# A change to a kernel

A Trainium2 kernel in raw Bass. Each change is traced through the code before it is run; then its result is given, and at the end why.

## The inputs

From the reference program:

~~~python
kernel_name = 'mk_seq_preln_d2_jaxref_r8_5fc204'
~~~

The reference program's inputs, by name, type and shape:

~~~text
L0_attn_x: float32 [16, 512, 128]
L0_attn_in_proj_w: bfloat16 [512, 128]
L0_attn_out_proj_w: bfloat16 [128, 256]
L0_attn_conv_w: bfloat16 [256, 1, 4]
L0_attn_conv_b: bfloat16 [256]
L0_attn_dt_proj_w: bfloat16 [256, 64]
L0_attn_dt_proj_b: bfloat16 [256]
L0_attn_x_proj_w: bfloat16 [96, 256]
L0_attn_A_log: bfloat16 [256, 16]
L0_attn_D_skip: bfloat16 [256]
L0_ffn_Wg: float32 [128, 8]
L0_ffn_bg: float32 [8]
L0_ffn_W1: float32 [8, 128, 128]
L0_ffn_b1: float32 [8, 128]
L0_ffn_W2: float32 [8, 128, 128]
L0_ffn_b2: float32 [8, 128]
L1_attn_gamma: float32 [128]
L1_attn_w_qkv: float32 [128, 3072]
L1_attn_w_out: float32 [1024, 128]
L1_ffn_Wr: float32 [48, 128]
L1_ffn_W1: float32 [48, 4, 128, 128]
L1_ffn_b1: float32 [48, 4, 128]
L1_ffn_W2: float32 [48, 4, 128, 32]
L1_ffn_b2: float32 [48, 4, 32]
~~~

## The kernel

This version passes the check below. Parts that the changes do not touch are left out, as marked.

~~~python
from contextlib import ExitStack
import numpy as np
import concourse.bass as bass
from concourse import mybir
F32 = mybir.dt.float32
F32R = mybir.dt.float32r
BF16 = mybir.dt.bfloat16
I32 = mybir.dt.int32
U32 = mybir.dt.uint32
I16 = mybir.dt.int16
U16 = mybir.dt.uint16
ALU = mybir.AluOpType
ACT = mybir.ActivationFunctionType
AX = mybir.AxisListType
P = 128
SEQ = 512
BATCH = 16
TPB = SEQ // P
NTILE = BATCH * TPB
# ... lines 20 to 29 left out
NE1 = 48
ROW = P + NE1
V_STEPS_B = 42
SEG = 4
CAP = 3 * TOKENS // (2 * NE1)
HALF = TOKENS // 2
SCORE_PARTS = 2
def constants(nc, ctx, prefix, specs, cst):
    tiles = {name: ctx.enter_context(nc.sbuf_tensor(prefix + name, shape, dt)) for name, shape, dt, _ in specs}
    loads = [(tiles[name][tuple([slice(None)] * len(shape))], cst[key]) for name, shape, dt, key in specs]
    return tiles, loads
ATTENTION_CONSTANTS = (
    ("w_q", [P, HEADS * DH], F32, "w_q"), ("w_k", [P, HEADS * DH], F32, "w_k"), ("w_v", [P, HEADS * DH], F32, "w_v"),
    ("w_o", [P, HEADS * DH // P, P], F32, "w_o"), ("gamma", [P, 1], F32, "gamma"), ("w_r", [P, NE1], F32, "w_r"),
    ("ident", [P, P], F32, "ident_f"))
CHOICE_CONSTANTS = (
# ... lines 46 to 49 left out
    ("fresh", [P, 8, NTILE], BF16, "fresh"),
    ("code", [P, 16, 8], I16, "code"),
    ("part", [P, 1], F32, "part"),
    ("tile_no", [P, NTILE, 8], BF16, "tile_no"),
    ("e_mask", [P, 2, 8], F32, "e_mask"),
    ("place", [P, 2 * 16, P], BF16, "place"),
    ("b1", [P, NE1, SEG], F32, "e_b1"),
    ("b2", [P, NE1], F32, "e_b2"))
def mamba_and_experts(nc, c, cst, x_all, decay_home, hc_home, NB):
    x_dram = c["x"].rearrange("(t p) d -> p t d", p=P)
    with ExitStack() as ctx:
        def sb(name, shape, dt):
            return ctx.enter_context(nc.sbuf_tensor("a_" + name, shape, dt))
        def pb(name, shape, dt=F32):
            return ctx.enter_context(nc.psum_tensor("a_" + name, shape, dt))
        def sem(name):
            return ctx.enter_context(nc.semaphore("a_" + name))
# ... lines 67 to 131 left out
        first = sb("first", [P, TPB], F32)
# ... lines 133 to 218 left out
        def wide_row(t):
            return t.unsqueeze(2).to_broadcast([P, TPB, P])
# ... lines 221 to 224 left out
        def _(sp):
            sp.dma_start(x_all[:, 0:TPB, :], x_dram[:, 0:TPB, :]).then_inc(loaded, 16)
            for dst, src in loads:
                sp.dma_start(dst, src).then_inc(loaded, 16)
            sp.dma_start(x_all[:, TPB:, :], x_dram[:, TPB:, :]).then_inc(x_loaded, 16)
            def c_rows(s, par):
                sp.wait_ge(proj_out, s + 1)
                sp.sem_inc(sp_go, 1)
                wait(sp, c_loaded[3], 16 * s)
                sp.sem_inc(sp_go, 1)
                sp.dma_start(bc_rows, proj[RANK + NST:RANK + 2 * NST, par, :]).then_inc(c_stored, 16)
                sp.wait_ge(c_stored, 16 * (s + 1))
                sp.sem_inc(sp_go, 1)
                for k in range(4):
                    wait(sp, hc_made, (s - 1) * NST + (k + 1) * CH)
                    sp.sem_inc(sp_go, 1)
                    sp.dma_start(c_row[:, k * CH:(k + 1) * CH, :],
                                 bc_rows[k * CH:(k + 1) * CH, :].partition_broadcast(P)).then_inc(c_loaded[k], 16)
            c_rows(0, 0)
            for dst, src in c["later"][0]:
                sp.dma_start(dst, src).then_inc(c["later"][1], 16)
            c_rows(1, 1)
            with sp.Fori(2, NB, 2) as s:
# ... lines 248 to 250 left out
        def _(pool):
# ... lines 252 to 257 left out
            def normalise(s):
# ... lines 259 to 266 left out
                pool.tensor_tensor(xn[:, :, :], centred[:, :, :], wide_row(rstd[:, :]), ALU.mult).then_inc(normed, 1)
            def half_series(s):
                pool.wait_ge(soft_done, 5 * s + 4)
                pool.tensor_tensor(ser[:, :, :], ser[:, :, :], ex[:, :, :], ALU.mult).then_inc(ser_done, 1)
# ... lines 271 to 275 left out
            def dus(s, par):
# ... lines 277 to 279 left out
                pool.tensor_tensor(du[:, par, :, :], delta[:, par, :, :], u[:, :, :], ALU.mult).then_inc(du_done, 1)
            def gate(s):
                pool.wait_ge(sig_done, 2 * s + 2)
                wait(pool, yg_done, s)
                pool.tensor_tensor(gz[:, :, :], z[:, :, :], sig_z[:, :, :], ALU.mult).then_inc(gz_done, 1)
            def hcs(s, n):
# ... lines 286 to 289 left out
                pool.tensor_tensor(hc[:, n % 2, :, :], h[:, n % 4, :, :],
                                   c_row[:, n, :].unsqueeze(1).to_broadcast([P, 2, SEQ]),
                                   ALU.mult).then_inc(hc_made, 1)
            def gated(m):
# ... lines 294 to 296 left out
                pool.tensor_tensor(yg[:, :, :], yt[:, :, :], gz[:, :, :], ALU.mult).then_inc(yg_done, 1)
# ... lines 298 to 300 left out
            def mix_normalise(m):
# ... lines 302 to 309 left out
                pool.tensor_tensor(xf[:, :, :], centred[:, :, :], wide_row(mix_rstd[:, :]),
                                   ALU.mult).then_inc(mix_normed, 1)
# ... lines 312 to 336 left out
            with nc.Fori(2, NB - 2, 2, engines=(mybir.EngineType.Pool,), hint_back_edge=True) as i:
# ... lines 338 to 346 left out
        def _(act):
# ... lines 348 to 351 left out
            def norm_flip(s):
                act.wait_ge(flipped, s + 1)
                act.activation(xn_t[:, :], turn_bf[:, 0:SEQ], ACT.Copy).then_inc(flip_out, 1)
            def x_copy(s):
                act.wait_ge(in_made, 3 * s + 1)
                act.activation(x_pad[:, :, TAPS - 1:], wide[:, :, :], ACT.Copy).then_inc(in_out, 1)
            def conv_copy(s):
                act.wait_ge(in_made, 3 * s + 2)
                act.activation(conv[:, :, :], wide[:, :, :], ACT.Copy).then_inc(in_out, 1)
# ... lines 361 to 366 left out
            def z_copy(s):
                act.wait_ge(in_made, 3 * s + 3)
                wait(act, gz_done, s)
                act.activation(z[:, :, :], wide[:, :, :], ACT.Copy).then_inc(in_out, 1)
# ... lines 371 to 377 left out
            def proj_copy(s, par):
# ... lines 379 to 381 left out
                act.activation(proj[:, par, :], wide[:, 0, :], ACT.Copy).then_inc(proj_out, 1)
            def dt_copy(s):
                act.wait_ge(dted, s + 1)
                wait(act, delta_done, s)
                act.activation(dt_raw[:, :, :], wide[:, :, :], ACT.Copy).then_inc(dt_out, 1)
# ... lines 387 to 398 left out
            def soft_half(s):
                act.wait_ge(soft_done, 5 * s + 3)
                wait(act, lp_done, s)
                act.activation(ser[:, :, :], ex[:, :, :], ACT.Copy, scale=-0.5, bias=1.0).then_inc(soft_done, 1)
# ... lines 403 to 413 left out
            def y_copy(m):
                act.wait_ge(y_added, (m + 1) * NST)
                wait(act, yt_done, m)
                act.activation(yb[:, :, :], y_ps[:, :, :], ACT.Copy).then_inc(y_out, 1)
            def skip_part(s):
                act.wait_ge(u_done, s + 1)
                wait(act, yt_done, s)
                for k in range(2):
                    ins = act.activation(ud[:, k, :], u[:, k, :], ACT.Copy, scale=scal[:, 12 + k:13 + k])
                ins.then_inc(ud_done, 1)
            def mix_copy(m):
                act.wait_ge(mixed, m + 1)
                wait(act, x1_done, m)
                act.activation(mix[:, :, :], s_ps[:, :].rearrange("p (t d) -> p t d", d=P), ACT.Copy).then_inc(mix_out, 1)
            def xf_copy(m):
                act.wait_ge(xf_flipped, m + 1)
                wait(act, upped, m * NE0)
                act.activation(xf_s[:, :], s_ps[:, :], ACT.Copy).then_inc(xf_out, 1)
            def choice_copies(m):
                act.wait_ge(chose_t, m + 1)
                wait(act, upped, m * NE0)
                act.activation(choice_s[:, :], s_ps[:, :], ACT.Copy).then_inc(choice_out, 1)
                act.activation(mask_s[:, :], s_ps[:, :], ACT.Copy).then_inc(choice_out, 1)
            def gelus(m, *experts):
                for e in experts:
                    act.wait_ge(upped, m * NE0 + e + 1)
                    wait(act, downed, m * NE0 + e - 1)
                    act.activation(act_h[:, e % 2, :], up_bank[e % 2], ACT.Gelu, bias=b1[:, e:e + 1]).then_inc(gelued, 1)
# ... lines 442 to 495 left out
            with nc.Fori(2, NB - 2, 2, engines=(mybir.EngineType.Activation,), hint_back_edge=True) as i:
# ... lines 497 to 507 left out
        def _(dve):
            dve.wait_ge(loaded, 16 * (NLOAD + 1))
            dve.wait_ge(prepared, 6)
            dve.tensor_scalar(a_neg[:, :, :], a_exp[:, :, :], -1.0, None, ALU.mult).then_inc(v_const, 1)
# ... lines 512 to 516 left out
            for k in range(2 * TAPS):
                dve.tensor_scalar(conv_d[:, k, :], ident_b[:, :], scal[:, k:k + 1], None, ALU.mult).then_inc(v_const, 1)
            dve.wait_ge(v_const, 5 + 2 * TAPS)
            def sums(s):
                wait(dve, normed, s)
                dve.sem_inc(v_go, 1)
# ... lines 523 to 526 left out
                dve.sem_inc(v_go, 1)
# ... lines 528 to 530 left out
            def silu(s):
# ... lines 532 to 534 left out
                dve.tensor_tensor(u[:, :, :], xc[:, :, :], sig_x[:, :, :], ALU.mult).then_inc(u_done, 1)
# ... lines 536 to 545 left out
            def mix_stat(m):
                dve.wait_ge(x1_done, m + 1)
                wait(dve, mix_normed, m)
                dve.sem_inc(v_go, 1)
# ... lines 550 to 553 left out
                dve.sem_inc(v_go, 1)
# ... lines 555 to 557 left out
            def choose(m):
                def per_tile(t):
                    return t.unsqueeze(2).to_broadcast([P, TPB, NE0])
                def per_expert(t):
                    return t.unsqueeze(1).to_broadcast([P, TPB, NE0])
# ... lines 563 to 569 left out
                dve.tensor_tensor(gate_rank, gate_top, per_expert(rank8[:, :]), ALU.mult).then_inc(choosing, 1)
# ... lines 571 to 573 left out
                dve.tensor_tensor(gate_one, gate_rank, per_tile(first[:, :]), ALU.is_equal).then_inc(choosing, 1)
                dve.wait_ge(choosing, m * 7 + 7)
                dve.tensor_copy(choice[:, :, 0:NE0], gate_one)
                dve.tensor_scalar(choice[:, :, MASK_ROW:MASK_ROW + NE0], gate_one, -1.0, SHUT,
                                  ALU.add, ALU.mult).then_inc(chosen, 1)
# ... lines 579 to 582 left out
            def scan(s, n, par):
# ... lines 584 to 587 left out
                dve.tensor_tensor(drive[:, :, :], du[:, par, :, :], b_ps[:, :].unsqueeze(1).to_broadcast([P, 2, SEQ]),
                                  ALU.mult).then_inc(drove, 1)
# ... lines 590 to 592 left out
                dve.tensor_tensor_scan(h[:, n % 4, :, :].rearrange("p a b -> p (a b)"),
                                       decay[:, n % 4, :, :].rearrange("p a b -> p (a b)"),
                                       drive[:, :, :].rearrange("p a b -> p (a b)"),
                                       0.0, ALU.mult, ALU.add).then_inc(scanned, 1)
# ... lines 597 to 617 left out
            with nc.Fori(2, NB - 2, 2, engines=(mybir.EngineType.DVE,), hint_back_edge=True) as i:
# ... lines 619 to 628 left out
        def _(pe):
# ... lines 630 to 761 left out
            with nc.Fori(2, NB - 2, 2, engines=(mybir.EngineType.PE,), hint_back_edge=True) as i:
# ... lines 763 to 775 left out
def attention(nc, c, w, loaded, x_all, keys, logits_all, run_max, NB):
    with ExitStack() as ctx:
        def sb(name, shape, dt=F32):
            return ctx.enter_context(nc.sbuf_tensor("b_" + name, shape, dt))
        def pb(name, shape, dt=F32):
            return ctx.enter_context(nc.psum_tensor("b_" + name, shape, dt))
        def sem(name):
            return ctx.enter_context(nc.semaphore("b_" + name))
# ... lines 784 to 808 left out
        number = sb("number", [P, TPB, NE1], I32)
        high = sb("high", [P, NE1])
# ... lines 811 to 861 left out
        NU = NPAIR * TPB
        AT_PROJECT, AT_ROW_FLIP, AT_LOGITS, AT_FLIP = 2, 6, 10, 26
        AT_ROW_STATS, AT_ROW_NORM = 3, 5
        AT_KEYS = {11: 0, 12: 1, 13: 2}
        AT_NORM = {14: 0, 16: 1, 18: 2, 20: 3, 22: 4}
        out_t = c["out"].rearrange("(t p) d -> p t d", p=P)
        rows_t = c["rows"].rearrange("(t p) d -> p t d", p=P)
        block = ctx.enter_context(nc.Block())
        @block.sync
# ... lines 871 to 877 stand in the diff
                sp.wait_ge(row_normed, i + 1)
                sp.dma_start(rows_t[:, bass.ds(i * TPB, TPB), 0:P], xl[:, :, :]).then_inc(row_stored, 16)
            sp.wait_ge(x3_stored, 16 * NB)
            sp.wait_ge(row_stored, 16 * NB)
        @block.gpsimd
        def _(pool):
# ... lines 884 to 896 left out
            def even(i, g):
                pool.wait_ge(inverted, i * NU + g + 1)
                pool.sem_inc(go, 1)
                for h in range(2):
                    pool.tensor_scalar(probs[:, g % 4, h, :], probs[:, g % 4, h, :], inv[:, g % 4, h:h + 1], None,
                                       ALU.mult).then_inc(evened, 1)
# ... lines 903 to 909 left out
                        root(norm_sums, norm_root, i + 1, i * 2 + 2)
                    if more and AT_NORM.get(g) == 2:
                        length(i + 1)
            root(norm_sums, norm_root, 0, 1)
            length(0)
# ... lines 915 to 921 stand in the diff
        @block.scalar
        def _(act):
            act.wait_ge(loaded, 16 * len(ATTENTION_CONSTANTS))
            act.wait_ge(v_prepared, 1)
            def norm_flip(n):
                act.wait_ge(flipped, n + 1)
                act.wait_ge(v_made, n * NPAIR) if not isinstance(n, int) or n else None
                act.activation(xn_t[:, :], m_ps[:, :], ACT.Copy, scale=gain[:, 0:1]).then_inc(flip_out, 1)
# ... lines 930 to 934 left out
            def turn_half(i, g, first):
                act.wait_ge(turned, i * NU + g + 1)
                act.wait_ge(summed, i * NU + g - 3) if not first or g >= 4 else None
                act.activation(probs_t[:, g % 4, 0, :, :], pt_ps[:, 0, :, :], ACT.Copy).then_inc(turn_out_act, 1)
            def o_copy(i, j):
# ... lines 940 to 942 left out
                act.activation(o_t[:, j, :], o_ps[:, :], ACT.Copy).then_inc(o_out, 1)
            def row_flip(i):
                act.wait_ge(row_flipped, i + 1)
                act.activation(xl_t[:, :], m_ps[:, :], ACT.Copy).then_inc(row_flip_out, 1)
            def sequence(i, first, more):
                for g in range(NU):
# ... lines 949 to 954 stand in the diff
                    else:
                        turn_half(i, g, first)
                    if g % 4 == 1:
                        if g > 1:
# ... lines 959 to 966 stand in the diff
            for g in range(2):
# ... lines 968 to 974 stand in the diff
            row_flip(NB - 1)
        @block.vector
        def _(dve):
            dve.wait_ge(loaded, 16 * len(ATTENTION_CONSTANTS))
            dve.wait_ge(prepared, 4)
# ... lines 980 to 982 left out
            def bn_stats(n, made):
                dve.sem_inc(go, 1)
# ... lines 985 to 987 left out
            def bn_aggr(n, made, sums_made):
                dve.wait_ge(made, n + 1)
                dve.sem_inc(go, 1)
# ... lines 991 to 993 left out
            def norm_step(n, k):
# ... lines 995 to 998 left out
                if k == 2:
                    dve.wait_ge(norm_root, n + 1)
                    dve.tensor_tensor(sq_norm[:, :], moments[:, :, 1], rstd[:, :], ALU.mult).then_inc(sq_step, 1)
                    dve.wait_ge(sq_step, 2 * n + 1)
                    dve.tensor_tensor(sq_norm[:, :], sq_norm[:, :], rstd[:, :], ALU.mult).then_inc(sq_step, 1)
                    dve.wait_ge(sq_step, 2 * n + 2)
                    dve.tensor_scalar(sq_norm[:, :], sq_norm[:, :], float(P), 0.0, ALU.mult,
                                      ALU.max).then_inc(sq_made, 1)
                if k == 3:
# ... lines 1008 to 1012 left out
                    dve.scalar_tensor_tensor(xscale[:, :], xscale[:, :], float(P) ** 0.5, rstd[:, :],
                                             ALU.mult, ALU.mult).then_inc(scale_made, 1)
                if k == 4:
                    dve.wait_ge(scale_made, n + 1)
                    for t in range(TPB):
                        ins = dve.tensor_scalar(xn[:, t, :], tiles(n)[:, t, :], moments[:, t, 0:1],
                                                xscale[:, t:t + 1], ALU.subtract, ALU.mult)
                    ins.then_inc(normed, 1)
            def q_copy(n, j, first=False):
                dve.wait_ge(q_made, n * NPAIR + j + 1)
                dve.wait_ge(scored, n * NU + 4 * j - 4) if not first or j >= 2 else None
                dve.tensor_scalar(q_t[:, j % 2, :], m_ps[:, :], DH ** -0.5, None, ALU.mult).then_inc(q_out, 1)
# ... lines 1025 to 1035 left out
            def invert(n, g):
                dve.wait_ge(exped, n * NU + g + 1)
                dve.reciprocal(inv[:, g % 4, :], sums[:, g % 2, :]).then_inc(inverted, 1)
# ... lines 1039 to 1050 left out
            def row_norm(i):
                dve.wait_ge(row_root, i + 1)
                dve.wait_ge(row_stored, i * 16) if not isinstance(i, int) or i else None
                for t in range(TPB):
                    ins = dve.tensor_scalar(xl[:, t, 0:P], tiles(i)[:, t, :], moments[:, t, 0:1],
                                            rstd[:, t:t + 1], ALU.subtract, ALU.mult)
                ins.then_inc(row_normed, 1)
            def logit_copy(i):
                dve.wait_ge(logits_made, i + 1)
                lg = m_ps[:, 0:TPB * NE1].rearrange("p (t e) -> p t e", e=NE1)
# ... lines 1061 to 1064 left out
            def key(i, k):
                upper, lower = keys
                halves = number[:, :, :].bitcast(U16).rearrange("p t (g e two) -> p g t e two", g=2, two=2)
                if k == 0:
                    dve.wait_ge(row_copied, i + 1)
                    dve.sem_inc(go, 1)
# ... lines 1071 to 1085 left out
            def sequence(i, first, more):
                for g in range(NU):
                    ahead = more or g + 2 < NU
                    if g % 2 == 0 and ahead:
                        maxes(i, g + 2)
                        maxes(i, g + 3)
                    if g % 2 == 1 and ahead:
                        invert(i, g + 1)
                        invert(i, g + 2)
# ... lines 1095 to 1123 left out
            q_copy(0, 0, True)
            k_copy(0, 0)
            v_copy(0, 0, True)
            q_copy(0, 1, True)
            maxes(0, 0)
            maxes(0, 1)
# ... lines 1130 to 1136 stand in the diff
            row_stat(NB - 1)
            row_norm(NB - 1)
            logit_copy(NB - 1)
            for k in range(3):
                key(NB - 1, k)
            dve.wait_ge(run_maxed, NB)
        @block.tensor
        def _(pe):
# ... lines 1145 to 1166 left out
            def score(n, g, first):
# ... lines 1168 to 1172 left out
                for half in range(SCORE_PARTS):
                    cols = slice(half * (SEQ // SCORE_PARTS), (half + 1) * (SEQ // SCORE_PARTS))
                    for h in range(2):
                        own_rows = slice(h * DH, h * DH + DH)
                        ins = pe.matmul(s_ps[:, g % 2, h, cols], q_t[own_rows, j % 2, t * P:(t + 1) * P],
                                        k_t[own_rows, j % 2, cols], start=half == 0, stop=half == SCORE_PARTS - 1,
                                        skip_group_check=True)
                ins.then_inc(scored, 1)
            def turn(i, g, first):
                pe.wait_ge(evened, 2 * (i * NU + g) + 2)
                if not first or g:
                    pe.wait_ge(turn_out_act, i * NU + g)
                    pe.wait_ge(turn_out_dve, i * NU + g)
                for h in range(2):
                    for kt in range(TPB):
                        ins = pe.transpose(pt_ps[:, h, kt, :], probs[:, g % 4, h, kt * P:(kt + 1) * P], ident[:, :])
                ins.then_inc(turned, 1)
# ... lines 1190 to 1214 left out
            def logits(i):
                pe.wait_ge(row_flip_out, i + 1)
                for t in range(TPB):
                    ins = pe.matmul(m_ps[:, t * NE1:(t + 1) * NE1], xl_t[:, t * P:(t + 1) * P], w_r[:, :],
                                    start=True, stop=True)
                ins.then_inc(logits_made, 1)
            def misc(i, g, first, more):
                if g % 4 == 3:
# ... lines 1223 to 1225 left out
                    elif g == AT_ROW_FLIP + 1 and not first:
# ... lines 1227 to 1247 left out
                if not first:
# ... lines 1249 to 1251 left out
                    if g == AT_ROW_FLIP:
# ... lines 1253 to 1259 left out
            def sequence(i, first, more):
                for g in range(NU):
                    for ahead in (g + 2, g + 3) if g % 2 == 0 else ():
                        if ahead < NU:
                            score(i, ahead, first)
                        elif more:
                            score(i + 1, ahead - NU, False)
                    turn(i, g, first)
# ... lines 1268 to 1272 left out
                            weigh(i - 1, NU + behind, False)
            norm_turn(0, first=True)
            project_q(0, 0, flip_out, 1)
            project_k(0, 0)
            project_v(0, 0)
            project_q(0, 1, v_out, 1)
# ... lines 1279 to 1285 stand in the diff
            weigh(NB - 1, NU - 1, False)
            out_project(NB - 1)
            row_turn(NB - 1)
            logits(NB - 1)
def chosen_experts(nc, c, cst, w, loaded, keys, logits, run_max):
    rows, out = c["rows"], c["out"]
    NG = 2
# ... lines 1293 to 1299 stand in the diff
    RW = 4
    SEG_OUT = P // SEG
    with ExitStack() as ctx:
        def sb(name, shape, dt=F32):
            return ctx.enter_context(nc.sbuf_tensor("c_" + name, shape, dt))
        def pb(name, shape, dt=F32):
            return ctx.enter_context(nc.psum_tensor("c_" + name, shape, dt))
        def sem(name):
            return ctx.enter_context(nc.semaphore("c_" + name))
        ident, ones, ones_b, before, fresh, code, part, tile_no, e_mask, place, b1, b2 = (
            w[spec[0]] for spec in CHOICE_CONSTANTS)
        upper, lower = keys
        coded = sb("coded", [P, 2, 16, NTILE, 8], BF16)
        search_home = coded[:, :, :, :, :].rearrange("p c b t e -> p (c b t e)")
        second, marks, above = (
            search_home[:, k * NTILE * NE1:(k + 1) * NTILE * NE1].bitcast(dt).rearrange("p (g t e) -> p g t e", g=NG,
                                                                                    t=NTILE)
# ... lines 1317 to 1321 left out
        top = sb("top", [NE1, 1])
        top_diag = sb("top_diag", [NE1, NE1])
        top_row = sb("top_row", [P, NE1])
        tests = sb("tests", [P, 4, NTILE, 8], BF16)
        kept = sb("kept", [P, 2, 8, NTILE], BF16)
        run = sb("run", [P, 2, 8, NTILE], BF16)
        order = sb("order", [P, 2, 8, NTILE])
        slot = sb("slot", [P, NTILE, 8], I16)
        digit = sb("digit", [P, 2, NTILE, 8], I16)
        hot_a = sb("hot_a", [P, NTILE, 16, 8], BF16)
# ... lines 1332 to 1337 stand in the diff
        xg = sb("xg", [P, RX, 2, ROW])
        xg_t = sb("xg_t", [P, 2, 2 * P])
        hid = sb("hid", [P, 2, SEG, 2 * P])
        inv = sb("inv", [P, 2])
        y = sb("y", [P, 2, 2 * P])
        yw = sb("yw", [P, 4, 2, P])
# ... lines 1344 to 1347 left out
        r_ps = pb("r_ps", [P, 2, 8, NTILE])
# ... lines 1349 to 1358 left out
        raised = sem("raised")
        rows_done = sem("rows_done")
        chained = sem("chained")
        ranked = sem("ranked")
        slotted = sem("slotted")
        hots = sem("hots")
# ... lines 1365 to 1370 stand in the diff
        w_in = [sem(f"w_in{k}") for k in range(RW)]
        gathered = [sem(f"gathered{k}") for k in range(RX)]
        flipped = sem("flipped")
        flip_out = sem("flip_out")
        upped = sem("upped")
        gelued = sem("gelued")
# ... lines 1377 to 1381 left out
        added = sem("added")
        block = ctx.enter_context(nc.Block())
        def wait(engine, semaphore, count):
            if count > 0:
                engine.wait_ge(semaphore, count)
        def rows_here(engine, e):
# ... lines 1388 to 1395 stand in the diff
        def _(sp):
            def weights(e):
                k = e % RW
                wait(sp, downed, e - RW + 1)
                sp.dma_start(w1[:, k, :, :], cst["e_w1"][e, :, :, :]).then_inc(w_in[k], 16)
                sp.dma_start(w2[:, k, :, :], cst["e_w2"][e, :, :, :]).then_inc(w_in[k], 16)
            sp.wait_ge(raised, 1)
            sp.dma_start(rows.rearrange("(t p) d -> p t d", p=P)[:, :, P:ROW], logits).then_inc(rows_done, 16)
            for e in range(NE1):
                weights(e)
        @block.gpsimd
        def _(pool):
            def gather(e):
                if e % 8 == 0:
                    pool.wait_ge(slotted, e // 8 + 1)
                wait(pool, weighed, e - RX + 1)
                for h in range(2):
                    pool.indirect_dma_start(
# ... lines 1414 to 1419 stand in the diff
                for h in range(2):
                    pool.indirect_dma_start(
                        out=out, out_offset=bass.IndirectOffsetOnAxis(ap=slot_token[:, e, h:h + 1], axis=0),
                        in_=yw[:, e % 4, h, :], in_offset=None, compute_op=ALU.add).then_inc(added, 16)
            pool.wait_ge(top_out, 1)
# ... lines 1425 to 1442 stand in the diff
                wait(act, upped, SEG * (e - 1))
                act.activation(xg_t[:, e % 2, :], t_ps[:, 0:2 * P], ACT.Copy).then_inc(flip_out, 1)
            def gelu(e, s):
                act.wait_ge(upped, SEG * e + s + 1)
                wait(act, downed, e - 1)
                act.activation(hid[:, e % 2, s, :], h_ps[:, s % 2, 0:2 * P], ACT.Gelu,
                               bias=b1[:, e, s:s + 1]).then_inc(gelued, 1)
            def y_out(e):
                act.wait_ge(downed, e + 1)
                wait(act, turned, e - 1)
                act.activation(y[:, e % 2, :], y_ps[:, 0:2 * P], ACT.Identity, bias=b2[:, e:e + 1]).then_inc(y_read, 1)
# ... lines 1454 to 1461 stand in the diff
                    gelu(e, s)
                    if s == 1 and e:
# ... lines 1464 to 1474 stand in the diff
            def add_up(g, n):
                pe.wait_ge(marked[g], n + 1)
                for k in range(NTILE // TILES_AT_ONCE):
                    tiles = slice(k * TILES_AT_ONCE, (k + 1) * TILES_AT_ONCE)
                    ins = pe.matmul(n_ps[:, g, 0:TILES_AT_ONCE * GE], ones_b[:, :],
                                    marks[:, g, tiles, :].rearrange("p t e -> p (t e)"),
                                    start=k == 0, stop=k == NTILE // TILES_AT_ONCE - 1)
                ins.then_inc(counted[g], 1)
            def rank(q):
                pe.wait_ge(chained, q + 1)
                for k in range(2):
                    place_in = r_ps[:, k, :, :].rearrange("p e t -> p (e t)")
                    if k == 1:
                        pe.matmul(place_in, ones_b[:, :], run[:, 0, :, NTILE - 1:NTILE].to_broadcast([P, 8, NTILE]),
                                  start=True, stop=False)
                    pe.matmul(place_in, ones_b[:, :], run[:, k, :, :].rearrange("p e t -> p (e t)"),
                              start=k == 0, stop=False)
                    ins = pe.matmul(place_in, before[:, :], kept[:, k, :, :].rearrange("p e t -> p (e t)"),
                                    start=False, stop=True)
                ins.then_inc(ranked, 1)
# ... lines 1495 to 1501 stand in the diff
                    ins = pe.matmul(o_ps[:, 0:256], hot_a[:, t, :, :].rearrange("p a e -> p (a e)"),
                                    coded[:, :, :, t, :].rearrange("p c b e -> p (c b) e"),
                                    start=t == 0, stop=t == NTILE - 1)
                ins.then_inc(inverted, 1)
            def put(q):
                pe.wait_ge(grouped, q + 1)
                for b in range(16):
                    ins = pe.matmul(o_ps[:, 256:288], place[:, b, :], spread[:, b, :, :, :].rearrange("p c h e -> p (c h e)"),
                                    start=b == 0, stop=b == 15)
                ins.then_inc(placed, 1)
            def turn(e):
                rows_here(pe, e)
                wait(pe, flip_out, e)
                for h in range(2):
                    ins = pe.transpose(t_ps[:, h * P:(h + 1) * P], xg[:, e % RX, h, 0:P], ident[:, :])
                ins.then_inc(flipped, 1)
# ... lines 1518 to 1542 left out
            pe.transpose(m_ps[0:NE1, 0:P], run_max[:, :], ident[:, :]).then_inc(top_t, 1)
            for n in range(32):
                for g in range(NG):
                    add_up(g, n)
                if n == 0:
                    pe.wait_ge(topped, 1)
                    pe.matmul(m_ps[:, 0:NE1], ones[0:NE1, :], top_diag[:, :], start=True, stop=True).then_inc(top_t, 1)
            rank(0)
# ... lines 1551 to 1573 stand in the diff
        def _(dve):
            step = [0]
            def own(ins):
                step[0] += 1
                ins.then_inc(v_step, 1)
                dve.wait_ge(v_step, step[0])
            def across(row, n):
                return row.unsqueeze(1).to_broadcast([P, NTILE, n])
            def mark(g, n):
                numbers, at = (upper, cut_u) if n < 16 else (second, cut_l)
                dve.tensor_tensor(marks[:, g, :, :], numbers[:, g, :, :], across(at[:, g, :], GE),
                                  ALU.is_ge).then_inc(marked[g], 1)
            def narrow(g, n):
                at, value = cut_u if n < 16 else cut_l, 2.0 ** (15 - n % 16)
# ... lines 1588 to 1590 left out
                own(dve.tensor_scalar(bit[:, g, :], count[:, g, :], float(CAP), value, ALU.is_ge, ALU.mult))
                own(dve.scalar_tensor_tensor(at[:, g, :], bit[:, g, :], -value / 2 if n % 16 < 15 else -1.0,
                                             at[:, g, :], ALU.add, ALU.add))
            def halve(g):
                at = across(cut_u[:, g, :], GE)
                own(dve.tensor_tensor(marks[:, g, :, :], upper[:, g, :, :], at, ALU.is_equal))
                own(dve.tensor_tensor(second[:, g, :, :], lower[:, g, :, :], marks[:, g, :, :], ALU.mult))
                own(dve.tensor_tensor(marks[:, g, :, :], upper[:, g, :, :], at, ALU.is_gt))
                own(dve.tensor_scalar(above[:, g, :, :], marks[:, g, :, :], 65535.0, None, ALU.mult))
                own(dve.tensor_tensor(second[:, g, :, :], second[:, g, :, :], above[:, g, :, :], ALU.add))
            def test(q):
                g, es = q // 3, slice(q % 3 * 8, q % 3 * 8 + 8)
                hi, lo = upper[:, g, :, es], lower[:, g, :, es]
                at_u, at_l = across(cut_u[:, g, es], 8), across(cut_l[:, g, es], 8)
                dve.tensor_tensor(tests[:, 0, :, :], hi, at_u, ALU.is_equal)
                dve.tensor_tensor(tests[:, 1, :, :], hi, at_u, ALU.is_gt)
# ... lines 1607 to 1617 stand in the diff
                                                 kept[:, k, :, :].rearrange("p e t -> p (e t)"), 0.0,
                                                 ALU.mult, ALU.add)
                ins.then_inc(chained, 1)
            def digits(q):
                dve.wait_ge(ranked, q + 1)
                own(dve.scalar_tensor_tensor(order[:, :, :, :].rearrange("p k e t -> p (k e t)"),
                                             r_ps[:, :, :, :].rearrange("p k e t -> p (k e t)"), 1.0,
                                             kept[:, :, :, :].rearrange("p k e t -> p (k e t)"), ALU.add, ALU.mult))
                own(dve.scalar_tensor_tensor(slot[:, :, :], order[:, 0, :, :].rearrange("p e t -> p t e"), -1.0,
                                             order[:, 1, :, :].rearrange("p e t -> p t e"), ALU.add, ALU.add))
                dve.tensor_single_scalar(digit[:, 0, :, :], slot[:, :, :], -16, ALU.bitwise_and)
                own(dve.tensor_single_scalar(digit[:, 1, :, :], slot[:, :, :], 15, ALU.bitwise_and))
            def hot_low(q):
                wait(dve, inverted, 4 * q)
                for b in range(16):
# ... lines 1633 to 1649 stand in the diff
                for n in range(2):
                    ins = dve.tensor_tensor(spread[:, :, n, :, :], o_ps[:, n * 128:(n + 1) * 128].rearrange(
                        "p (b e) -> p b e", e=8).unsqueeze(2).to_broadcast([P, 16, 2, 8]),
                        e_mask[:, :, :].unsqueeze(1).to_broadcast([P, 16, 2, 8]), ALU.mult)
                ins.then_inc(grouped, 1)
            def tokens(q):
                dve.wait_ge(placed, q + 1)
                own(dve.tensor_copy(low[:, :, :], sized(0)))
                dve.scalar_tensor_tensor(slot_token[:, 8 * q:8 * q + 8, :], sized(1), float(P), low[:, :, :],
                                         ALU.mult, ALU.add).then_inc(slotted, 1)
            def sized(n):
                return i_ps[:, n, :, :].rearrange("p h e -> p e h")
            def result(e):
# ... lines 1663 to 1666 left out
                for h in range(2):
                    ins = dve.tensor_scalar(yw[:, e % 4, h, :], back_ps[:, h * P:(h + 1) * P],
                                            xg[:, e % RX, h, P + e:P + e + 1], inv[:, e % 2:e % 2 + 1],
                                            ALU.mult, ALU.mult)
# ... lines 1671 to 1674 left out
            for n in range(32):
# ... lines 1676 to 1681 left out
                if n == 0:
                    dve.wait_ge(top_t, 1)
                    own(dve.tensor_reduce(top[:, :], m_ps[0:NE1, 0:P], AX.X, ALU.max))
                    own(dve.tensor_scalar(top_diag[:, :], ident[0:NE1, 0:NE1], top[:, 0:1], None, ALU.mult))
                    dve.sem_inc(topped, 1)
                if n == 2:
                    dve.wait_ge(top_t, 2)
                    dve.tensor_copy(top_row[:, :], m_ps[:, 0:NE1]).then_inc(top_out, 1)
# ... lines 1690 to 1719 stand in the diff
    bf = a["L0_attn_in_proj_w"].dtype
    def chan(v):
        return np.ascontiguousarray(v.reshape(2, P, *v.shape[1:]).swapaxes(0, 1))
    pick_b = np.zeros((P, NST, P), bf)
    for n in range(NST):
        pick_b[RANK + n, n, :] = 1
    pick_e = np.zeros((P, NE0, P), bf)
    for e in range(NE0):
# ... lines 1728 to 1758 left out
    code = np.broadcast_to(np.arange(0, 256, 16)[:, None], (P, 16, 8)).astype(np.int16)
# ... lines 1760 to 1764 left out
    out.update({
        "ones_b": np.ones((P, P), bf), "before": -(r[:, None] >= r).astype(np.float32).astype(bf),
        "fresh": np.broadcast_to(np.arange(NTILE) > 0, (P, 8, NTILE)).astype(bf),
        "ones": np.ones((P, P), np.float32), "code": code,
        "part": r.astype(np.float32).reshape(P, 1),
        "tile_no": np.broadcast_to(np.arange(NTILE)[:, None], (P, NTILE, 8)).astype(bf),
        "e_mask": e_mask, "place": place,
        "e_w1": a["L1_ffn_W1"].transpose(0, 2, 1, 3), "e_w2": a["L1_ffn_W2"].transpose(0, 2, 1, 3),
        "e_b1": a["L1_ffn_b1"].transpose(2, 0, 1), "e_b2": a["L1_ffn_b2"].reshape(NE1, P).T,
    })
    return {k: np.ascontiguousarray(v) for k, v in out.items()}
def program(nc, x, out, cst):
    rows = nc.dram_tensor("token_rows", [TOKENS, ROW], F32).ap()
    with ExitStack() as ctx:
        key_home = ctx.enter_context(nc.sbuf_tensor("key_home", [P, NTILE, 64], F32))
        run_max = ctx.enter_context(nc.sbuf_tensor("run_max", [P, NE1], F32))
# ... lines 1781 to 1783 left out
        x_all = ctx.enter_context(nc.sbuf_tensor("x_all", [P, NTILE, P], F32))
        with ExitStack() as stream_ctx:
            weights, weight_loads = constants(nc, stream_ctx, "attention_", ATTENTION_CONSTANTS, cst)
            c = {"x": x, "out": out, "rows": rows,
                 "later": (weight_loads, attention_loaded), "last": (choice_loads, choice_loaded)}
            mamba_and_experts(nc, c, cst, x_all, key_home[:, :, :], choice["place"][:, :, :], BATCH)
            half = NTILE * NE1 // 2
            words = key_home[:, :, :].rearrange("p t e -> p (t e)")
            keys = tuple(words[:, k * half:(k + 1) * half].bitcast(dt).rearrange("p (g t e) -> p g t e", g=2, t=NTILE)
                         for k, dt in enumerate((I16, U16)))
            logits = x_all[:, :, 0:NE1]
# ... lines 1795 to 1808 left out
~~~

## The check

Each version is built for the chip and then run in the instruction-level simulator with its race detector on. The run must end, and the outputs must be finite and agree with the reference within bounds. A version can fail by a data race, a semaphore race, a deadlock, NaN or inf, wrong values, a read of memory that it has not written, or a refusal by the build. The simulator fills memory that was never written with NaN and refuses most reads of bytes that still belong to an earlier tile. The race detector takes semaphore waits and drains, with what follows from them, as order. Queue order serves between TensorE's matmuls and transposes, except in the row-tile case below; on another engine it does not order a compute instruction's write after an earlier compute instruction's read, whatever the distance. It also counts as data races, when nothing orders them, two engines on one PSUM bank and 32-partition quadrant, reads included; two matmuls from different row tiles of one tiling mode into one bank and quadrant; and two Pool instructions in which different Q7 cores both read or both write the same 16 partitions, the cores being counted from each operand's start partition. A wait on an engine's compute instruction covers its earlier compute instructions. Most reads of SBUF or PSUM bytes last written under another tensor's name are refused, padding included.

## Change 1, to the kernel above

~~~diff
--- before.py
+++ after.py
@@ -871,7 +871,7 @@
         def _(sp):
             for dst, src in c["last"][0]:
                 sp.dma_start(dst, src).then_inc(c["last"][1], 16)
-            with sp.Fori(0, NB) as i:
+            for i in range(NB):
                 sp.wait_ge(x3_done, i + 1)
                 sp.dma_start(out_t[:, bass.ds(i * TPB, TPB), :],
                              x_all[:, bass.ds(i * TPB, TPB), :]).then_inc(x3_stored, 16)
@@ -915,7 +915,7 @@
             even(0, 0)
             even(0, 1)
             sequence(0, True, True)
-            with nc.Fori(1, NB - 1, engines=(mybir.EngineType.Pool,), hint_back_edge=True) as i:
+            for i in range(1, NB - 1):
                 sequence(i, False, True)
             sequence(NB - 1, False, False)
             root(row_sums, row_root, NB - 1, 2 * NB)
@@ -949,6 +949,8 @@
                     if g % 2 == 0 and (more or g + 2 < NU):
                         exps(i, g + 2, 0)
                         turn_half(i, g, first)
+                        if g == AT_ROW_FLIP and not first:
+                            row_flip(i - 1)
                         exps(i, g + 2, 1)
                         exps(i, g + 3, 0)
                         exps(i, g + 3, 1)
@@ -959,8 +961,6 @@
                             o_copy(i, g // 4 - 1)
                         elif not first:
                             o_copy(i - 1, NPAIR - 1)
-                    if g == AT_ROW_FLIP and not first:
-                        row_flip(i - 1)
                     if g == AT_FLIP and more:
                         norm_flip(i + 1)
             norm_flip(0)
@@ -968,7 +968,7 @@
                 for h in range(2):
                     exps(0, g, h)
             sequence(0, True, True)
-            with nc.Fori(1, NB - 1, engines=(mybir.EngineType.Activation,), hint_back_edge=True) as i:
+            for i in range(1, NB - 1):
                 sequence(i, False, True)
             sequence(NB - 1, False, False)
             o_copy(NB - 1, NPAIR - 1)
@@ -1130,7 +1130,7 @@
             invert(0, 0)
             invert(0, 1)
             sequence(0, True, True)
-            with nc.Fori(1, NB - 1, engines=(mybir.EngineType.DVE,), hint_back_edge=True) as i:
+            for i in range(1, NB - 1):
                 sequence(i, False, True)
             sequence(NB - 1, False, False)
             residual(NB - 1)
@@ -1279,7 +1279,7 @@
             score(0, 0, True)
             score(0, 1, True)
             sequence(0, True, True)
-            with nc.Fori(1, NB - 1, engines=(mybir.EngineType.PE,), hint_back_edge=True) as i:
+            for i in range(1, NB - 1):
                 sequence(i, False, True)
             sequence(NB - 1, False, False)
             weigh(NB - 1, NU - 2, False)
@@ -1293,7 +1293,6 @@
     GE = NE1 // NG
     NPLACE = NE1 // 8
     TILES_AT_ONCE = 4
-    HT = NTILE // 2
     QT = NTILE // 4
     RX = 8
     LEAD = 4
@@ -1332,6 +1331,7 @@
         hot_b = sb("hot_b", [P, 16, NTILE, 8], BF16)
         spread = sb("spread", [P, 16, 2, 2, 8], BF16)
         low = sb("low", [P, 8, 2])
+        warm = sb("warm", [P, 1])
         slot_token = sb("slot_token", [P, NE1, 2], U32)
         w1 = sb("w1", [P, RW, SEG, P])
         w2 = sb("w2", [P, RW, SEG, SEG_OUT])
@@ -1365,6 +1365,7 @@
         coded_s = sem("coded_s")
         highs = sem("highs")
         tiled = sem("tiled")
+        first_sent = sem("first_sent")
         inverted = sem("inverted")
         grouped = sem("grouped")
         placed = sem("placed")
@@ -1388,8 +1389,6 @@
             engine.wait_ge(gathered[e % RX], 32 * (e // RX + 1))
         def steps(e):
             return [(q, e - (8 * q - 16)) for q in range(2, NPLACE) if 0 <= e - (8 * q - 16) < 12]
-        def half(hf):
-            return slice(hf * HT, (hf + 1) * HT)
         def quarter(k):
             return slice(k * QT, (k + 1) * QT)
         @block.sync
@@ -1414,6 +1413,12 @@
                         out=xg[:, e % RX, h, :], out_offset=None, in_=rows,
                         in_offset=bass.IndirectOffsetOnAxis(ap=slot_token[:, e, h:h + 1], axis=0)
                     ).then_inc(gathered[e % RX], 16)
+            def ahead(e):
+                if e == LEAD:
+                    return ()
+                if e == LEAD + 1:
+                    return 2 * LEAD, 2 * LEAD + 1
+                return (e + LEAD,) if e + LEAD < NE1 else ()
             def add(e):
                 pool.wait_ge(weighed, e + 1)
                 wait(pool, added, 32 * e)
@@ -1425,18 +1430,20 @@
             pool.tensor_tensor(logits, logits, top_row[:, :].unsqueeze(1).to_broadcast([P, NTILE, NE1]),
                                ALU.subtract).then_inc(lowered, 1)
             pool.wait_ge(rows_done, 16)
-            for e in range(LEAD):
+            gather(0)
+            pool.sem_inc(first_sent, 1)
+            for e in range(1, LEAD):
                 gather(e)
             for e in range(NE1):
                 add(e)
-                if e + LEAD < NE1:
-                    gather(e + LEAD)
+                for n in ahead(e):
+                    gather(n)
             pool.wait_ge(added, 32 * NE1)
         @block.scalar
         def _(act):
-            def code_part(q, hf):
+            def code_part(q, k):
                 act.wait_ge(hots, q + 1)
-                act.activation(coded[:, 0, :, half(hf), :], hot_b[:, :, half(hf), :], ACT.Copy,
+                act.activation(coded[:, 0, :, quarter(k), :], hot_b[:, :, quarter(k), :], ACT.Copy,
                                scale=part[:, 0:1]).then_inc(coded_s, 1)
             def turn_out(e):
                 act.wait_ge(flipped, e + 1)
@@ -1454,8 +1461,9 @@
             act.wait_ge(loaded, 16 * len(CHOICE_CONSTANTS))
             act.wait_ge(lowered, 1)
             act.activation(logits, logits, ACT.Exp).then_inc(raised, 1)
-            code_part(0, 0)
-            code_part(0, 1)
+            for k in range(4):
+                code_part(0, k)
+            act.activation(warm[:, :], part[:, :], ACT.Gelu)
             turn_out(0)
             for e in range(NE1):
                 for s in range(SEG):
@@ -1464,11 +1472,10 @@
                         y_out(e - 1)
                     if s == 2 and e + 1 < NE1:
                         turn_out(e + 1)
-                code_part(1, 0) if e == 1 else None
-                code_part(1, 1) if e == 2 else None
+                for k in range(4):
+                    code_part(1, k) if e == min(k + 1, 3) else None
                 for q, k in steps(e):
-                    code_part(q, 0) if k == 5 else None
-                    code_part(q, 1) if k == 7 else None
+                    code_part(q, k - 5) if 5 <= k < 9 else None
             y_out(NE1 - 1)
         @block.tensor
         def _(pe):
@@ -1495,7 +1502,7 @@
             def invert(q, k):
                 if k == 0:
                     wait(pe, slotted, q)
-                pe.wait_ge(coded_s, 2 * q + k // 2 + 1)
+                pe.wait_ge(coded_s, 4 * q + k + 1)
                 pe.wait_ge(highs, 4 * q + k + 1)
                 pe.wait_ge(tiled, 4 * q + k + 1)
                 for t in range(k * QT, (k + 1) * QT):
@@ -1551,23 +1558,24 @@
             for k in range(4):
                 invert(0, k)
             put(0)
+            turn(0)
             rank(1)
-            turn(0)
             for e in range(NE1):
                 up(e, 0)
                 up(e, 1)
                 down(e - 1) if e else None
                 turn(e + 1) if e + 1 < NE1 else None
+                for q, k in steps(e):
+                    rank(q) if k == 3 else None
+                put(1) if e == 5 else None
                 up(e, 2)
                 turn_back(e - 1) if e else None
                 up(e, 3)
-                for k in range(4):
-                    invert(1, k) if e == 2 + k // 2 else None
-                put(1) if e == 4 else None
                 for q, k in steps(e):
-                    rank(q) if k == 3 else None
                     invert(q, k - 7) if 7 <= k < 11 else None
                     put(q) if k == 11 else None
+                for k in range(4):
+                    invert(1, k) if e == min(k + 2, 4) else None
             down(NE1 - 1)
             turn_back(NE1 - 1)
         @block.vector
@@ -1607,11 +1615,12 @@
                 dve.tensor_tensor(tests[:, 2, :, :], lo, at_l, ALU.is_gt)
                 own(dve.tensor_tensor(tests[:, 3, :, :], lo, at_l, ALU.is_equal))
                 own(dve.tensor_tensor(tests[:, 2, :, :], tests[:, 2, :, :], tests[:, 0, :, :], ALU.mult))
-            def chain(q):
+            def keep(q):
                 by_expert = [tests[:, k, :, :].rearrange("p t e -> p e t") for k in range(4)]
                 wait(dve, ranked, q)
                 dve.tensor_tensor(kept[:, 1, :, :], by_expert[3], by_expert[0], ALU.mult)
                 own(dve.tensor_tensor(kept[:, 0, :, :], by_expert[2], by_expert[1], ALU.add))
+            def chain(q):
                 for k in range(2):
                     ins = dve.tensor_tensor_scan(run[:, k, :, :].rearrange("p e t -> p (e t)"),
                                                  fresh[:, :, :].rearrange("p e t -> p (e t)"),
@@ -1633,17 +1642,15 @@
                     ins = dve.tensor_scalar(hot_b[:, b, :, :], digit[:, 1, :, :], float(b), None, ALU.is_equal)
                 own(ins)
                 dve.sem_inc(hots, 1)
-            def hot_high(q):
-                for k in range(4):
-                    dve.tensor_tensor(hot_a[:, quarter(k), :, :],
-                                      digit[:, 0, quarter(k), :].unsqueeze(2).to_broadcast([P, QT, 16, 8]),
-                                      code[:, :, :].unsqueeze(1).to_broadcast([P, QT, 16, 8]),
-                                      ALU.is_equal).then_inc(highs, 1)
-            def with_tile(q):
-                for k in range(4):
-                    dve.tensor_tensor(coded[:, 1, :, quarter(k), :], hot_b[:, :, quarter(k), :],
-                                      tile_no[:, quarter(k), :].unsqueeze(1).to_broadcast([P, 16, QT, 8]),
-                                      ALU.mult).then_inc(tiled, 1)
+            def hot_high(q, k):
+                dve.tensor_tensor(hot_a[:, quarter(k), :, :],
+                                  digit[:, 0, quarter(k), :].unsqueeze(2).to_broadcast([P, QT, 16, 8]),
+                                  code[:, :, :].unsqueeze(1).to_broadcast([P, QT, 16, 8]),
+                                  ALU.is_equal).then_inc(highs, 1)
+            def with_tile(q, k):
+                dve.tensor_tensor(coded[:, 1, :, quarter(k), :], hot_b[:, :, quarter(k), :],
+                                  tile_no[:, quarter(k), :].unsqueeze(1).to_broadcast([P, 16, QT, 8]),
+                                  ALU.mult).then_inc(tiled, 1)
             def collect(q):
                 dve.wait_ge(inverted, 4 * q + 4)
                 wait(dve, placed, q)
@@ -1690,30 +1697,47 @@
             for g in range(NG):
                 narrow(g, 31)
             test(0)
+            keep(0)
             chain(0)
             test(1)
             digits(0)
             hot_low(0)
-            hot_high(0)
-            with_tile(0)
+            for k in range(4):
+                hot_high(0, k)
+                with_tile(0, k)
+            keep(1)
             collect(0)
             tokens(0)
+            dve.wait_ge(first_sent, 1)
             chain(1)
             digits(1)
             hot_low(1)
+            for k in range(2):
+                hot_high(1, k)
             for e in range(NE1):
+                collect(1) if e == 4 else None
+                tokens(1) if e == 5 else None
                 result(e)
-                hot_high(1) if e == 0 else None
-                with_tile(1) if e == 1 else None
-                collect(1) if e == 3 else None
-                tokens(1) if e == 4 else None
+                if e == 0:
+                    hot_high(1, 2)
+                    hot_high(1, 3)
+                    with_tile(1, 0)
+                if e == 1:
+                    for k in range(1, 4):
+                        with_tile(1, k)
                 for q, k in steps(e):
-                    test(q) if k == 0 else None
+                    if k == 0:
+                        test(q)
+                        keep(q)
                     chain(q) if k == 1 else None
-                    digits(q) if k == 3 else None
-                    hot_low(q) if k == 4 else None
-                    hot_high(q) if k == 5 else None
-                    with_tile(q) if k == 6 else None
+                    digits(q) if k == 2 else None
+                    hot_low(q) if k == 3 else None
+                    if 4 <= k < 6:
+                        hot_high(q, 2 * k - 8)
+                        hot_high(q, 2 * k - 7)
+                    if 6 <= k < 8:
+                        with_tile(q, 2 * k - 12)
+                        with_tile(q, 2 * k - 11)
                     collect(q) if k == 10 else None
                     tokens(q) if k == 11 else None
 def host_arrays(a):
~~~

### Trace

1. Hunks in order.
- Attention, SP, Pool, ACT, DVE, PE: `Fori` becomes a Python `range`; i is now an int.
- ACT `row_flip(i - 1)` moves from late in step g=6 to just after `turn_half` of that step (m_ps, xl_t, row_flipped, row_flip_out).
- Experts: `HT` and `half` go; `warm` [P,1] and semaphore `first_sent` arrive.
- Pool: `ahead` regroups gathers; `first_sent` is raised after gather(0).
- ACT: `code_part` works in quarters, four coded_s per q; a Gelu writes `warm`.
- PE: the invert wait becomes `4 * q + k + 1`; turn(0) goes before rank(1); rank, put(1) and invert(1,k) move.
- DVE: `keep` is split from `chain`; hot_high and with_tile go by quarter; the schedule moves.

2. Unrolling. The Pool, ACT, DVE and PE bodies already ran with int i at 0 and NB-1. Guards such as `if not isinstance(n, int) or n` emit the wait for n of 1 to 15. SP `bass.ds(i * TPB, TPB)` takes ints, as residual and row code did at the ends. Semaphore targets keep the same numbers. Closes.

3. row_flip earlier: can ACT block on it while exps(i,8,1) or exps(i,9) is needed? The guard is g=6 with g+2=8 below NU, since AT_FLIP=26 needs NU above 26, so the call is always made. It waits for row_turn(i-1) on PE. PE at g=6 runs score 8 and 9, then turn(i,6), which needs evened for 6, hence invert 6 at DVE g=5 and exps 6 at ACT g=4: all earlier. row_turn needs row_norm; AT_ROW_NORM is 5, and DVE reaches invert 8 only at g=7, so nothing feeding row_norm could need exps 8 even before the change. The m_ps wait ahead of row_turn is left out; the next m_ps user printed is the AT_ROW_FLIP + 1 branch. xl_t reuse: logits(i-2) precedes row_turn(i-1) on PE, and `act.wait_ge(row_flipped, i + 1)` covers it. No cycle on printed lines.

4. `warm`: ACT writes it once, nobody reads it. `part` is covered by ACT's `loaded` wait. Gelu has the default bias, as the Exp line does. An extra 4 bytes. Closes.

5. first_sent. DVE waits after tokens(0). Pool: gather(0) waits slotted 1, raised by tokens(0), and rows_done, raised through ACT `raised` and SP. Neither needs DVE's chain(1). PE does put(0), then turn(0), which needs gathered[0] of 32, then rank(1), which needs chained 2. DVE is released by the gather's issue, so chain(1) follows. No cycle.

6. `ahead`. Initially 0..3; e=0..3 give 4..7; e=4 none; e=5 gives 8, 9; e=6 gives 10; e=43 gives 47. Each once. gather(8) waits slotted 2 and weighed 1; gather(9) weighed 2. Pool at e=5 has already waited weighed 6, and tokens(1) precedes result(5) on DVE, so both hold. PE turn(8) comes at e=7. gather(16) follows add(12); tokens(2) is at DVE e=11. gather(40) follows add(36); tokens(5) is at e=35. Closes.

7. Counts. coded_s: four per q from ACT in order, code_part(0,0..3), then (1,0) at e=1, (1,1) at e=2, (1,2) and (1,3) at e=3, (2,0) at e=5. The wait `4 * q + k + 1` agrees. highs and tiled also rise k=0..3 per q.

8. keep and chain. keep(1) runs after digits(0), which waited ranked 1 and closed with `own`, so kept's PE and DVE readers are past. test(1) rewrites tests after keep(0)'s second op, whose `own` covers the first. chain(1) writes run; rank(0) read it and `wait(dve, ranked, q)` in keep has passed. keep(2) at e=0 waits ranked 2, already met in digits(1). r_ps: rank(1) waits chained 2, and DVE issues chain(1) only after digits(0)'s read was waited. Closes.

9. First trips. DVE e=0: result(0), hot_high(1,2), (1,3), with_tile(1,0), test(2), keep(2). e=1: result(1), with_tile(1,1..3), chain(2). e=2: result(2), digits(2). Does digits(2) overwrite `digit` under hot_high(1)? test(2)'s `own` comes after hot_high(1,3), and a wait covers earlier instructions. digits(2) needs ranked 3: PE rank(2) at e=3 between turn(4) and up(3,2), needing chained 3 from DVE e=1. result(2) needs turn_back(2), in the same PE trip after rank(2). No cycle.

10. hot_low(2) at DVE e=3 waits inverted 8. PE gives invert(1,0) at e=2, (1,1) at e=3, (1,2) and (1,3) at the end of e=4. PE through e=4 needs turn_back(3), gathers up to 5 (issued after add(1)), coded_s 8 from ACT e=3, tiled 8 from DVE e=1. None needs anything after DVE result(3). The wait orders the hot_b and coded overwrites after with_tile(1) and code_part(1), since invert waited on both. ACT's code_part(2) comes behind hots 3, hence after inverted 8.

11. collect(1) at DVE e=4 before result(4): inverted 8 already met. PE put(1) at e=5 waits grouped 2, then turn_back(4) frees result(4). tokens(1) follows at e=5. A reversed order would have hung, but collect(1) comes before `result(e)`. o_ps bank: invert(1,0) waits slotted 1, put(1) waits grouped 2, invert(2,0) at e=7 waits slotted 2; so DVE reads and PE writes of that bank never meet. Nothing else writes that bank between invert(1,0) and (1,3): put(1) moved to e=5, so the start flag cannot clear a partial sum.

12. Middle trip, q=2 against q=3. e=8: test(3), keep(3), ranked 3 met. e=9: chain(3). e=10: collect(2) then digits(3); collect needs inverted 12 from PE e=10's end, digits needs rank(3) at PE e=11 before up(11,2). Neither needs later DVE work. PE e=11's put(2) needs collect(2), after result(10), whose turn_back(10) is earlier in that PE trip. DVE e=11: result(11), tokens(2), hot_low(3) with inverted 12. ACT code_part(3,0) at e=13 needs hot_low(3), whose result(11) needs y_out(11), at ACT e=12. Last q=5 runs e=24..35, the same pattern.

13. turn(0) before rank(1): where t_ps lies is left out, but the search's PSUM reads ended before put(0), and loop turns already run beside rank and digits. rank between turn and up uses r_ps, ordered by chained.

14. Weighing. Every moved write keeps a semaphore path, and no cycle appears. The riskiest is hot_low(2) at e=3, rewriting hot_b early and stalling DVE; it closes with `wait(dve, inverted, 4 * q)` and invert(1,3) at PE e=4. The row_flip move has an unseen m_ps wait as residual risk. The forecast is a pass.

Verdict before the run: it passes the check (chance of passing: 87 in 100).

### Result

The version passed the check. It also gave the right result on a Trainium2 chip.

## Why change 1 passed

A near version deadlocked:

~~~text
DeadlockException: Deadlock detected!
simulate(): machine quiescent with 6 timeline(s) still parked — deadlock:
  Core 0: DVE waits for PE, PE waits for PL, PL waits for DVE.
  The program has branches, so an instruction said to be still to come may never run.
  Core 0: DVE is stuck at I-37085 (Reciprocal, kernel.py:1668): c_turned (Sem248) is 6 and must be >= 7. PE I-34907 (Matmult, kernel.py:1546) would add 1, but comes 8 instructions after I-34897, where PE is stuck; 41 more instructions would add to it.
[cut]
~~~

From that version to this one (the hunks that bear on the fault; 5 others are left out):

~~~diff
--- before.py
+++ after.py
@@ -1416,8 +1415,8 @@
                     ).then_inc(gathered[e % RX], 16)
             def ahead(e):
-                if e in (4, 5):
+                if e == LEAD:
                     return ()
-                if e in (6, 7):
-                    return 2 * e - 4, 2 * e - 3
+                if e == LEAD + 1:
+                    return 2 * LEAD, 2 * LEAD + 1
                 return (e + LEAD,) if e + LEAD < NE1 else ()
             def add(e):
~~~

The change regroups the gathers so that `ahead` skips e=4, and the cycle it must avoid runs PE, Pool, DVE. In trip 7 PE issues `turn(e + 1)`, that is turn(8), before `turn_back(e - 1)`, that is turn_back(6); `result(6)` needs that turn_back. So gather(8) must not depend on `result(6)`.

The line that keeps this right is `if e == LEAD + 1:` with `return 2 * LEAD, 2 * LEAD + 1`. Gathers 8 and 9 follow add(5), which waits weighed 6. `result(5)` supplies it from turn_back(5) in PE trip 6, one trip before turn(8). `tokens(1)` also stands before `result(5)`.

The near version returned nothing for 4 and 5 and sent 8 and 9 at e=6, after add(6). That add waits weighed 7, which is `result(6)`. Its message shows DVE at the Reciprocal with c_turned 6 against 7, PE waiting for Pool and Pool for DVE. The message does not print the Pool or PE waits; likely they are `pool.wait_ge(weighed, e + 1)` at e=6 and `rows_here(pe, e)` at e=8. The slotted wait of gather(8) stands behind add(6) in Pool's queue, so slotted was not the obstacle. The rule comes from the code: a queue blocked at a wait issues nothing behind it.

The trace in hindsight. Step 6 decided the gather question: "at e=5 has already waited weighed 6" and "PE turn(8) comes at e=7" recount correctly. It stopped short of joining them: weighed 6 needs turn_back(5) in PE trip 6, ahead of turn(8). That join is what the near version lacks, and step 14 named hot_low(2) as riskiest instead. Steps 10 to 12 recount correctly, including inverted 8, put(1) at e=5 and collect(2) at e=10.

Step 3 leaned on the left-out row_turn and step 13 on the left-out place of t_ps, and step 11 took the o_ps bank's users partly on trust; the pass settles these doubts for the simulator's check, and the chip result was right as well.

To carry over. When prefetch DMAs are regrouped behind per-item waits, check for each item that the completion its issue waits on can be reached before the consuming engine's queue blocks on that item; here gather(8) may follow add(5) but not add(6).
